# A change to a kernel

A Trainium2 kernel in raw Bass. Each change is traced through the code before it is run; then its result is given, and at the end why.

## The inputs

From the reference program:

~~~python
kernel_name = 'mk_seq_postln_d2_jaxref_r8_4fcd9f'
~~~

The reference program's inputs, by name, type and shape:

~~~text
L0_attn_x: float32 [4, 512, 128]
L0_attn_W_qkv: float32 [384, 128]
L0_attn_W_out: float32 [128, 128]
L0_ffn_shared_w1: float32 [512, 128]
L0_ffn_shared_w2: float32 [128, 512]
L0_ffn_experts_w1: float32 [8, 512, 128]
L0_ffn_experts_w2: float32 [8, 128, 512]
L0_ffn_gate_w: float32 [8, 128]
L1_attn_norm_w: float32 [128]
L1_attn_W_in: float32 [128, 512]
L1_attn_conv_w: float32 [256, 1, 4]
L1_attn_W_x: float32 [256, 96]
L1_attn_W_dt: float32 [64, 256]
L1_attn_b_dt: float32 [256]
L1_attn_A_log: float32 [256, 16]
L1_attn_D_param: float32 [256]
L1_attn_W_out: float32 [256, 128]
L1_ffn_w_router: float32 [128, 8]
L1_ffn_w_gate: float32 [8, 128, 512]
L1_ffn_w_up: float32 [8, 128, 512]
L1_ffn_w_down: float32 [8, 512, 128]
L1_ffn_ws_gate: float32 [128, 512]
L1_ffn_ws_up: float32 [128, 512]
L1_ffn_ws_down: float32 [512, 128]
~~~

## The kernel

This version passes the check below. Parts that the changes do not touch are left out, as marked.

~~~python
import numpy as np
import concourse.bass as bass
from concourse import mybir
from contextlib import ExitStack, contextmanager
F32 = mybir.dt.float32
BF16 = mybir.dt.bfloat16
I32 = mybir.dt.int32
U32 = mybir.dt.uint32
ALU = mybir.AluOpType
ACT = mybir.ActivationFunctionType
AXX = mybir.AxisListType.X
ds = bass.ds
P = 128
D = 128
NB = 4
S = 512
QT = S // P
T = NB * S
NT = T // P
NE = 8
HID = 512
HB = HID // P
ROUTED = (2 * T + NE * (P - 1)) // P
SLOTS = NT + ROUTED
ROWS = ROUTED * P
CLEAR = 3
XW = D + 2
BACK = 4 * T
EI = 256
EH = EI // P
NS = 16
KC = 4
DTR = 64
BC = 2 * NS
LN_EPS = 1e-5
RMS_EPS = 1e-6
SCALE = float(D) ** -0.5
NEVER = -3.0e38
class Steps:
    def __init__(self, eng, sem):
        self.eng, self.sem, self.n, self.marks = eng, sem, 0, 0
    def mark(self, ins):
        ins.then_inc(self.sem, 1)
        self.n = self.n + 1
        self.marks += 1
    def link(self, ins):
        self.mark(ins)
        self.eng.wait_ge(self.sem, self.n)
    @contextmanager
    def loop(self, lo, hi, per):
        base, before = self.n, self.marks
        with self.eng.Fori(0, hi - lo) as i:
            self.n = base + i * per
            yield i + lo
            assert self.marks - before == per, (self.marks - before, per)
        self.n = base + (hi - lo) * per
class Share:
    def __init__(self, sem, base):
        self.sem, self.base = sem, base
    def at(self, n):
        return self.sem, n + self.base
def build(nc, a, out):
    ctx = ExitStack()
    with ctx:
        def sb(name, shape, dt=F32):
            return ctx.enter_context(nc.sbuf_tensor(name, shape, dt))
        def sem(name):
            return ctx.enter_context(nc.semaphore(name))
        xs = [nc.dram_tensor(f"xs{l}", (ROWS, XW), F32).ap() for l in range(2)]
        xn_rows = nc.dram_tensor("xn_rows", (T, D), F32).ap()
        y_shared = nc.dram_tensor("y_shared", (T, D), F32).ap()
        y_choice = nc.dram_tensor("y_choice", (2 * T, D), F32).ap()
        x_all = sb("x_all", [P, NT * XW])
        ident = sb("ident", [P, P])
        ones = sb("ones", [P, P])
        before = sb("before", [P, P])
        wq = sb("wq", [P, D]); wk = sb("wk", [P, D]); wv = sb("wv", [P, D]); woT = sb("woT", [P, D])
        wqk = sb("wqk", [P, D]); wvo = sb("wvo", [P, D])
        gate = [sb(f"gate{l}", [P, NE]) for l in range(2)]
        w1 = sb("w1", [P, (NE + 1) * HID])
        w2 = sb("w2", [P, (NE + 1) * HID])
# ... lines 82 to 90 left out
        b_dt = sb("b_dt", [P, EH])
        a_log = sb("a_log", [P, EH * NS])
        a_neg = sb("a_neg", [P, EH * NS])
        d_par = sb("d_par", [P, EH])
        w_out = sb("w_out", [P, EH, D])
        diag = sb("diag", [P, EH * KC, P])
        sel = sb("sel", [3 * BC, BC * P], BF16)
        normed = sb("normed", [P, QT, D])
        normT = sb("normT", [P, S])
        pre = sb("pre", [P, QT, D])
        stats = sb("stats", [P, QT, 6])
        stats_n = sb("stats_n", [P, QT])
        mv = sb("mv", [P, QT, 2])
# ... lines 104 to 132 left out
        def area(at, *shape):
            n = int(np.prod(shape))
            v = work[:, at:at + n]
            if len(shape) == 2:
                v = v.rearrange("p (a b) -> p a b", a=shape[0])
            return v
# ... lines 139 to 157 left out
        res = area(9472, S)
        dA = [area(9984 + 1024 * k, EH, S) for k in range(2)]
        st, hc = ([wide[:, (2 * j + k) * EH * S:(2 * j + k + 1) * EH * S].rearrange("p (h t) -> p h t", h=EH)
                   for k in range(2)] for j in range(2))
        def halves_in(w, at):
            return w[:, at:at + EH * S].rearrange("p (h t) -> p h t", h=EH)
        dbu = [halves_in(w1, k * EH * S) for k in range(2)]
        yg = halves_in(w1, 2 * EH * S); one_w = halves_in(w1, 3 * EH * S)
        cc = [w2[:, k * S:(k + 1) * S] for k in range(2)]
        dts = w2[0:DTR, 2 * S:3 * S]
        hc += [halves_in(w2, (4 + k * EH) * S) for k in range(2)]
        d_diag = [wq, wk]
        hi = sb("hi", [3 * BC, S], BF16); mid = sb("mid", [3 * BC, S], BF16)
        parts = sb("parts", [3 * BC, S], BF16)
        ps = ctx.enter_context(nc.psum_tensor("ps", [P, 8, 512], F32))
        def bank(k, n=512):
            return ps[:, k, 0:n]
        def tile_of(ap, t):
            return ap[:, ds(t * D, D)]
        def x_tile(t):
            return x_all[:, ds(t * XW, D)]
        def x_seq(b):
            return x_all[:, ds(b * QT * XW, QT * XW)].rearrange("p (q w) -> p q w", w=XW)[:, :, 0:D]
        def tiles(ap):
            return ap.rearrange("p (q d) -> p q d", d=D)
        def layers(name, per_layer):
            s = sem(name)
            return [Share(s, l * per_layer) for l in range(2)]
        def fills(k):
            return (SLOTS - k + 3) // 4
        ld_x = sem("ld_x"); ld_gate = sem("ld_gate"); ld_att = sem("ld_att"); ld_f0 = sem("ld_f0"); ld_f1 = sem("ld_f1"); ld_ss = sem("ld_ss")
        zero_set = sem("zero_set"); xs_zeroed = sem("xs_zeroed")
        consts = sem("consts"); diag_set = sem("diag_set")
# ... lines 191 to 197 left out
        normed_set = layers("normed_set", NB); kept = layers("kept", NB)
        xs_stored = layers("xs_stored", 16 * NB)
# ... lines 200 to 222 left out
        a_set = sem("a_set"); ssq_set = sem("ssq_set"); rms_set = sem("rms_set"); xn_set = sem("xn_set")
        xn_ps = sem("xn_ps"); xnT_set = sem("xnT_set"); xi_ps = sem("xi_ps"); z_ps = sem("z_ps"); xi_set = sem("xi_set")
        conv_ps = sem("conv_ps"); conv_th = sem("conv_th"); z_th = sem("z_th"); xa_set = sem("xa_set")
        zs_set = sem("zs_set"); dtl_ps = sem("dtl_ps"); bc_ps = sem("bc_ps"); dts_set = sem("dts_set"); hi_set = sem("hi_set")
        parts_set = sem("parts_set"); dl_ps = sem("dl_ps"); soft_abs = sem("soft_abs"); soft_exp = sem("soft_exp")
        soft_ln = sem("soft_ln"); soft_fix = sem("soft_fix"); du_set = sem("du_set"); delta_set = sem("delta_set")
        b_ps = sem("b_ps"); c_ps = sem("c_ps"); dA_set = sem("dA_set"); cc_set = sem("cc_set")
        dbu_set = sem("dbu_set"); st_set = sem("st_set"); hc_set = sem("hc_set"); y_sum = sem("y_sum")
        yg_set = sem("yg_set"); o_ps = sem("o_ps"); o_added = sem("o_added")
        block = ctx.enter_context(nc.Block())
        LOOP_LO = NT + 4 + 1
        LOOP_TRIPS = (SLOTS - 2 - LOOP_LO) // 4
        COUNT_STEP, EGAP_STEP = -1, 1
        def slot_steps(loop, step):
            for i in range(-2, LOOP_LO):
                step(0, i)
            with loop as m:
                for k in range(4):
                    step(m, LOOP_LO + k)
            for i in range(LOOP_LO + 4 * LOOP_TRIPS, SLOTS + 1):
                step(0, i)
        before_ps, tiles_ps = (ps[:, 0, P + k * NT * NE:P + (k + 1) * NT * NE] for k in range(2))
        GROUPS = (((0, 1), (1, NB)), ((0, NB // 2), (NB // 2, NB)))
        def valid(i, n=SLOTS):
            return not isinstance(i, int) or 0 <= i < n
        ROUTE_STEPS = 9
        def wait_pos(eng, s, value):
            if isinstance(value, int) and value <= 0:
                return
            eng.wait_ge(*s.at(value))
        @block.sync
        def _(sp):
            def load_seq(b):
                if not isinstance(b, int):
                    sp.wait_ge(xbT_ps, b)
                sp.dma_start(xb, a["x"][ds(b * S, S), :].rearrange("(q p) d -> p q d", p=P)).then_inc(xb_loaded, 16)
            def load_weights(done, *pairs):
                for dst, name in pairs:
                    sp.dma_start(dst[:], a[name]).then_inc(done, 16)
            load_seq(0)
            load_weights(ld_att, (wq, "wq"), (wk, "wk"), (wv, "wv"), (woT, "woT"))
            load_weights(ld_gate, (gate[0], "gate0"), (gate[1], "gate1"))
            sp.dma_start(x_all[:].rearrange("p (t w) -> p t w", w=XW)[:, :, 0:D],
                         a["x"].rearrange("(t p) d -> p t d", p=P)).then_inc(ld_x, 16)
            with sp.Fori(1, NB) as b:
                load_seq(b)
            load_weights(ld_ss, (norm_w, "norm_w"), (w_in, "w_in"), (conv, "conv"), (w_dtl, "w_dtl"), (w_bc3, "w_bc3"),
                         (w_dt, "w_dt"), (b_dt, "b_dt"), (a_log, "a_log"), (d_par, "d_par"), (w_out, "w_out"))
            def moe(l):
                def keep_rows(b):
                    sp.wait_ge(*normed_set[l].at(b + 1))
                    sp.dma_start(xn_rows[ds(b * S, S), :].rearrange("(q p) d -> p q d", p=P),
                                 normed[:, :, :]).then_inc(xs_stored[l].sem, 16)
                def load(i, k, rows, w):
                    if not isinstance(i, int) or i >= 4:
                        sp.wait_ge(*xT_set[l].at(i - 3))
                    sp.dma_start(xin[k % 4][:, 0:w], rows).then_inc(xin_loaded[l][k % 4].sem, 16)
                def load_own(i, k):
                    load(i, k, xn_rows[ds(i * P, P), :], D)
                def load_routed(i, k):
                    load(i, k, xs[l][ds((i - NT) * P, P), :], XW)
                with sp.Fori(0, NB - 1) as b:
                    keep_rows(b)
                sp.wait_ge(*xs_stored[l].at(16 * (NB - 1)))
                for i in range(4):
                    load_own(i, i)
                keep_rows(NB - 1)
                sp.wait_ge(*xs_stored[l].at(16 * NB))
                with sp.Fori(0, (NT - 4) // 4) as m:
                    for k in range(4):
                        load_own(m * 4 + (k + 4), k)
                sp.wait_ge(*scattered[l].at(16 * 2 * NT))
                trips = ROUTED // 4
                with sp.Fori(0, trips) as m:
                    for k in range(4):
                        load_routed(m * 4 + (NT + k), k)
                for i in range(NT + 4 * trips, SLOTS):
                    load_routed(i, i)
                for k in range(4):
                    sp.wait_ge(*ys_stored[l][k].at(16 * NT // 4))
                    sp.wait_ge(*ys_sent[l][k].at(16 * (fills(k) - NT // 4)))
                for b in range(NB):
                    if b >= 2:
                        sp.wait_ge(*gathered[l][b % 2].at(b // 2 * 48))
                    for dst, src in ((shared, y_shared[b * S:(b + 1) * S, :]), (y_k[0], y_choice[b * S:(b + 1) * S, :]),
                                     (y_k[1], y_choice[T + b * S:T + (b + 1) * S, :])):
                        sp.dma_start(tiles(dst[:, b * S:(b + 1) * S]), src.rearrange("(q p) d -> p q d", p=P))\
                            .then_inc(gathered[l][b % 2].sem, 16)
            moe(0)
            load_weights(ld_f1, (wg, "wg"), (wu, "wu"), (wd, "wd"))
            moe(1)
            with sp.Fori(0, NB) as b:
                sp.wait_ge(*layer_out[1].at(b + 1))
                sp.dma_start(out[ds(b * S, S), :].rearrange("(q p) d -> p q d", p=P),
                             x_seq(b)).then_inc(out_stored, 16)
            sp.wait_ge(out_stored, 16 * NB)
        @block.tensor
        def _(pe):
            mm_ = nc.tensor.matmul
            tr = nc.tensor.transpose
            pe.wait_ge(ld_att, 64)
            mm_(bank(5, P), wq[:, :], wk[:, :], start=True, stop=True).then_inc(w_ps, 1)
            mm_(bank(6, P), wv[:, :], woT[:, :], start=True, stop=True).then_inc(w_ps, 1)
            pe.wait_ge(consts, 4)
            pe.wait_ge(w_set, 2)
            def project(b):
# ... lines 329 to 332 left out
                pe.wait_ge(xbT_set, b + 1)
                mm_(bank(5), wqk[:, :], xbT, start=True, stop=True).then_inc(qm_ps, 1)
                for q in range(QT):
                    last = mm_(ps[:, 6, q * P:(q + 1) * P], xbT[:, q * P:(q + 1) * P], wvo[:, :], start=True, stop=True)
                last.then_inc(v_ps, 1)
            def router(l, b):
                pe.wait_ge(*normed_set[l].at(b + 1))
                for q in range(QT):
                    last = tr(ps[:, 5, q * P:(q + 1) * P], normed[:, q, :], ident[:, :])
# ... lines 342 to 348 left out
            def attend(b, first, final):
                pe.wait_ge(qmT_set, b + 1)
                for q in range(QT):
                    mm_(bank(q), qmT[:, q * P:(q + 1) * P], xbT, start=True, stop=True).then_inc(scores_ps, 1)
                pe.wait_ge(v_set, b + 1)
                if not final:
                    project(b + 1)
                def turn(q):
                    pe.wait_ge(probs_set, b * QT + (q + 1))
                    if q > 0 or not first:
                        pe.wait_ge(pT_set, b * QT + q)
                    for k in range(QT):
                        last = tr(ps[:, 7, k * P:(k + 1) * P], probs[:, q, k * P:(k + 1) * P], ident[:, :])
                    last.then_inc(pT_ps, 1)
                def context(q):
                    pe.wait_ge(pT_set, b * QT + (q + 1))
                    if q == 0 and not first:
                        pe.wait_ge(ctx_added, b)
                    for k in range(QT):
                        last = mm_(ps[:, 4, q * P:(q + 1) * P], pT[q % 2][:, k * P:(k + 1) * P],
                                   tile_of(v_all, b * QT + k), start=(k == 0), stop=(k == QT - 1))
                    last.then_inc(ctx_ps, 1)
# ... lines 371 to 388 left out
                def counts():
                    pe.wait_ge(*mask_set[l].at(1))
                    pe.wait_ge(*xT_set[l].at(COUNT_STEP + 2))
                    flat = mask[:, :, :].rearrange("p t e -> p (t e)")
                    mm_(before_ps, before[:, :], flat, start=True, stop=True)
                    mm_(tiles_ps, ones[:, :], flat, start=True, stop=True).then_inc(count_ps[l].sem, 1)
                    pe.wait_ge(*counts_taken[l].at(1))
# ... lines 396 to 447 left out
            pe.wait_ge(diag_set, EH * KC + EH)
            pe.wait_ge(consts, 5)
            pe.wait_ge(a_set, 2)
            def turn_xn(x):
                pe.wait_ge(xn_set, x + 1)
                for q in range(QT):
                    last = tr(ps[:, 5, q * P:(q + 1) * P], xn[:, q, :], ident[:, :])
                last.then_inc(xn_ps, 1)
            def project_x(x):
                pe.wait_ge(xnT_set, x + 1)
                for h in range(EH):
                    mm_(bank(5 - h), w_in[:, h * P:(h + 1) * P], xnT, start=True, stop=True).then_inc(xi_ps, 1)
            def convolve(x, h, taps):
                if taps[0] == 0:
                    pe.wait_ge(xi_set, x * EH + (h + 1))
                for k in taps:
                    last = mm_(bank(5 - h), diag[:, h * KC + k, :], xi[:, h, k:k + S], start=(k == 0), stop=(k == KC - 1))
                if taps[-1] == KC - 1:
                    last.then_inc(conv_ps, 1)
            def project_dt_low(x):
                pe.wait_ge(xa_set, x * EH + EH)
                for h in range(EH):
                    last = mm_(ps[0:DTR, 5, :], w_dtl[:, h, :], xa[:, h, :], start=(h == 0), stop=(h == EH - 1))
                last.then_inc(dtl_ps, 1)
            def project_dt(x):
                pe.wait_ge(dts_set, x + 1)
                for h in range(EH):
                    last = mm_(bank(4 + h), w_dt[:, h * P:(h + 1) * P], dts, start=True, stop=True)
                last.then_inc(dl_ps, 1)
            def project_bc(x):
                for h in range(EH):
                    last = mm_(ps[0:3 * BC, 3, :], w_bc3[:, h, :], xa[:, h, :], start=(h == 0), stop=(h == EH - 1))
                last.then_inc(bc_ps, 1)
            def project_z(b):
                pe.wait_ge(soft_abs, b + 1)
                for h in range(EH):
                    mm_(bank(3 + h), w_in[:, EI + h * P:EI + (h + 1) * P], xnT, start=True, stop=True).then_inc(z_ps, 1)
            def project_out(b):
                for q in range(QT):
                    for h in range(EH):
                        last = mm_(ps[:, 3, q * P:(q + 1) * P], yg[:, h, q * P:(q + 1) * P], w_out[:, h, :],
                                   start=(h == 0), stop=(h == EH - 1))
                last.then_inc(o_ps, 1)
            def turn_normed(b):
                pe.wait_ge(*normed_set[1].at(b + 1))
                for q in range(QT):
                    last = tr(ps[:, 3, q * P:(q + 1) * P], normed[:, q, :], ident[:, :])
                last.then_inc(nT_ps[1].sem, 1)
            def route_out(b):
                pe.wait_ge(*nT_set[1].at(b + 1))
                for q in range(QT):
                    last = mm_(ps[:, 3, q * NE:(q + 1) * NE], normT[:, q * P:(q + 1) * P], gate[1][:, :],
                               start=True, stop=True)
                last.then_inc(logit_ps[1].sem, 1)
            def spread_b(n, j):
                if not isinstance(n, int) or n >= 2:
                    pe.wait_ge(dbu_set, n - 1)
                mm_(bank(j % 2), sel[:, j * P:(j + 1) * P], parts[:, :], start=True, stop=True).then_inc(b_ps, 1)
            def spread_c(n, j):
                if not isinstance(n, int) or n >= 1:
                    pe.wait_ge(cc_set, n)
                mm_(bank(2), sel[:, (j + NS) * P:(j + NS + 1) * P], parts[:, :], start=True, stop=True).then_inc(c_ps, 1)
            def add_up(n, j):
                pe.wait_ge(hc_set, n + 1)
                for h in range(EH):
                    last = mm_(bank(6 + h), ident[:, :], hc[j % 4][:, h, :], start=False, stop=(j == NS - 1))
                last.then_inc(y_sum, 1)
            def states(b, after, before):
                pe.wait_ge(parts_set, b + 1)
                spread_b(b * NS, 0)
                if after:
                    add_up(b * NS - 2, NS - 2)
                for j in range(NS):
                    if j < NS - 1:
                        spread_b(b * NS + (j + 1), j + 1)
                    spread_c(b * NS + j, j)
                    if j == 0:
                        project_z(b)
                        if after:
                            add_up(b * NS - 1, NS - 1)
                    if j == 1 and before:
                        turn_xn(b + 1)
                    if j == 2:
                        if after:
                            pe.wait_ge(yg_set, b)
                        for h in range(EH):
                            mm_(bank(6 + h), d_diag[h][:, :], xa[:, h, :], start=True, stop=False)
                    if j == 3:
                        pe.wait_ge(zs_set, b * EH + EH)
                        if before:
                            project_x(b + 1)
                        if after:
                            project_out(b - 1)
                    if after:
                        if j == 8:
                            turn_normed(b - 1)
                        if j == 9:
                            route_out(b - 1)
                    if before:
                        if j in (4, 5):
                            convolve(b + 1, 0, ((0, 1), (2, 3))[j - 4])
                        if j in (6, 7):
                            convolve(b + 1, 1, ((0, 1), (2, 3))[j - 6])
                        if j == 9:
                            project_dt_low(b + 1)
                        if j == 10:
                            project_dt(b + 1)
                        if j == 11:
                            if after:
                                pe.wait_ge(*logits_set[1].at(b))
                            project_bc(b + 1)
                    if j >= 2:
                        add_up(b * NS + (j - 2), j - 2)
# ... lines 561 to 579 left out
        def _(act):
            A = nc.scalar.activation
            steps = Steps(act, act_step)
            def cp(dst, src, **kw):
                return A(dst, src, ACT.Copy, **kw)
            act.wait_ge(w_ps, 1)
# ... lines 586 to 588 left out
            def project(b):
                act.wait_ge(xbT_ps, b + 1)
                cp(xbT, bank(6)).then_inc(xbT_set, 1)
            def values(b):
                act.wait_ge(v_ps, b + 1)
                cp(v_all[:, ds(b * S, S)], bank(6)).then_inc(v_set, 1)
            def router(l, b, k=5):
                act.wait_ge(*nT_ps[l].at(b + 1))
                cp(normT[:, :], bank(k)).then_inc(nT_set[l].sem, 1)
            def attend(b, first, final):
                def soften(q):
                    act.wait_ge(nmax_set, b * QT + (q + 1))
                    A(probs[:, q, :], bank(q), ACT.Exp, bias=nmx[:, q:q + 1], scale=SCALE,
                      accum_out=rs[:, q:q + 1]).then_inc(probs_set, 1)
# ... lines 603 to 623 left out
            def moe(l):
                def exp_gaps():
                    act.wait_ge(*gap_set[l].at(1))
                    A(egap[:, :], gap[:, :], ACT.Exp).then_inc(egap_set[l].sem, 1)
                    if l:
                        act.wait_ge(*gap_set[l].at(2))
                        A(sc[:, :, :], l2[:, :, :], ACT.Exp).then_inc(egap_set[l].sem, 1)
                def step(m, k):
                    i = m * 4 + k
                    h, t, y = i + 1, i, i - 1
                    if isinstance(m, int) and i == EGAP_STEP:
                        exp_gaps()
                    if valid(h):
                        p = (k + 1) % 2
                        act.wait_ge(*h_ps[l].at(h + 1))
                        wait_pos(act, hs_set[l], h - 1)
                        A(th[p], bank(4 + p), ACT.Tanh, scale=0.5).then_inc(th_set[l].sem, 1)
                    if valid(t):
                        p = k % 2
                        act.wait_ge(*hT_ps[l].at(t + 1))
                        wait_pos(act, y_ps[l], t - 1)
                        cp(hT[p], bank(2 + p)).then_inc(hT_set[l].sem, 1)
                    if valid(y):
                        q = (k - 1) % 4
                        act.wait_ge(*y_ps[l].at(y + 1))
                        if isinstance(y, int) and y < NT + 4:
                            wait_pos(act, ys_stored[l][q], y // 4 * 16)
                        else:
                            wait_pos(act, ys_sent[l][q], (m + ((k - 1) // 4 - NT // 4)) * 16)
                        A(yout[q][:, :], bank(1, D), ACT.Copy, scale=0.5).then_inc(yout_set[l].sem, 1)
                        if isinstance(y, int) and y < NT:
                            act.wait_ge(*yout_set[l].at(y + 1))
                            act.dma_start(y_shared[y * P:(y + 1) * P, :], yout[q][:, :]).then_inc(ys_stored[l][q].sem, 16)
                slot_steps(act.Fori(0, LOOP_TRIPS), step)
                if l:
                    for g in range(2):
                        deviate(l, g)
            def deviate(l, g):
                first, end = GROUPS[l][g]
                act.wait_ge(*var_set[l].at(g + 1))
                A(srt[:, first * QT:end * QT], all_mv[:, first * QT:end * QT, 1], ACT.Sqrt).then_inc(std_set[l].sem, 1)
            def squares(b):
                act.wait_ge(*layer_out[0].at(b + 1))
                for q in range(QT):
                    last = A(tile_of(shared, b * QT + q), x_tile(b * QT + q), ACT.Square, scale=D ** -0.5,
                             accum_out=ssq[:, b * QT + q:b * QT + q + 1])
                last.then_inc(ssq_set, 1)
# ... lines 671 to 673 left out
            def scale_rows(x):
                for q in range(QT):
                    last = A(xn[:, q, :], x_tile(x * QT + q), ACT.Copy, scale=rms[:, ds(x * QT + q, 1)])
                last.then_inc(xn_set, 1)
            def take_xnT(x):
                act.wait_ge(xn_ps, x + 1)
                A(xnT, bank(5), ACT.Copy, scale=norm_w[:, 0:1]).then_inc(xnT_set, 1)
            def take_xi(x):
                for h in range(EH):
                    act.wait_ge(xi_ps, x * EH + (h + 1))
                    cp(xi[:, h, KC - 1:KC - 1 + S], bank(5 - h)).then_inc(xi_set, 1)
            def tanh_conv(x, h):
                act.wait_ge(conv_ps, x * EH + (h + 1))
                A(u1[:, h, :], bank(5 - h), ACT.Tanh).then_inc(conv_th, 1)
            def take_dt_low(x):
                act.wait_ge(dtl_ps, x + 1)
                cp(dts, ps[0:DTR, 5, :]).then_inc(dts_set, 1)
            def soft_parts(x):
                act.wait_ge(dl_ps, x + 1)
# ... lines 693 to 696 left out
                    last = A(u3[:, h, :], bank(4 + h), ACT.Relu, bias=b_dt[:, h:h + 1])
                last.then_inc(soft_abs, 1)
                act.wait_ge(act_step, steps.n)
                A(u2, u1, ACT.Exp, scale=-1.0).then_inc(soft_exp, 1)
            def take_hi(x):
                act.wait_ge(bc_ps, x + 1)
                cp(hi[:, :], ps[0:3 * BC, 3, :]).then_inc(hi_set, 1)
            def soft_log(x):
                act.wait_ge(soft_exp, x + 1)
                A(u1, u2, ACT.Ln, bias=1.0).then_inc(soft_ln, 1)
            def tanh_z(b):
                for h in range(EH):
                    act.wait_ge(z_ps, b * EH + (h + 1))
                    A(u2[:, h, :], bank(3 + h), ACT.Tanh, scale=0.5).then_inc(z_th, 1)
            def keep(b):
                act.wait_ge(*normed_set[1].at(b + 1))
                cp(x_seq(b), normed[:, :, :]).then_inc(kept[1].sem, 1)
            def decay(n, j):
                if not isinstance(n, int) or n >= 2:
                    act.wait_ge(st_set, n - 1)
                for h in range(EH):
                    lo = 1 if h else 0
                    last = A(dA[j % 2][:, h, lo:S], delta[:, h, lo:S], ACT.Exp, scale=a_neg[:, j + h * NS:j + h * NS + 1])
                last.then_inc(dA_set, 1)
            def take_c(n, j):
                act.wait_ge(c_ps, n + 1)
                if not isinstance(n, int) or n >= 2:
                    act.wait_ge(hc_set, n - 1)
                cp(cc[j % 2], bank(2)).then_inc(cc_set, 1)
            def states(b, after, before):
                act.wait_ge(delta_set, b + 1)
                decay(b * NS, 0)
                for j in range(NS):
                    if j < NS - 1:
                        decay(b * NS + (j + 1), j + 1)
                    take_c(b * NS + j, j)
                    if j == 0 and before:
                        scale_rows(b + 1)
                    if j == 1:
                        tanh_z(b)
                    if after:
                        if j == 7:
                            keep(b - 1)
                        if j == 8:
                            router(1, b - 1, 3)
                    if before:
                        if j == 1:
                            take_xnT(b + 1)
                        if j == 3:
                            take_xi(b + 1)
                        if j == 5:
                            tanh_conv(b + 1, 0)
                        if j == 7:
                            tanh_conv(b + 1, 1)
                        if j == 9:
                            take_dt_low(b + 1)
                        if j == 10:
                            soft_parts(b + 1)
                        if j == 12:
                            take_hi(b + 1)
                        if j == 12:
                            soft_log(b + 1)
# ... lines 759 to 782 left out
        def _(dve):
            V = nc.vector
            steps = Steps(dve, dve_step)
            link = steps.link
            def take_qm(b):
                dve.wait_ge(qm_ps, b + 1)
                V.tensor_copy(qmT, bank(5)).then_inc(qmT_set, 1)
            def take_logits(l, b, k=6):
                dve.wait_ge(*logit_ps[l].at(b + 1))
                V.tensor_copy(logits[:].rearrange("p t e -> p (t e)")[:, ds(b * QT * NE, QT * NE)],
                              ps[:, k, 0:QT * NE]).then_inc(logits_set[l].sem, 1)
            def norm_stats(done):
                for q in range(QT):
                    steps.mark(V.bn_stats(stats[:, q, :], pre[:, q, :]))
                dve.wait_ge(dve_step, steps.n)
                V.tensor_copy(stats_n[:, :], stats[:, :, 0])
                for q in range(QT - 1):
                    V.bn_aggr(mv[:, q, :], stats[:, q, :])
                done(V.bn_aggr(mv[:, QT - 1, :], stats[:, QT - 1, :]))
            NORM_STEPS = QT
            def norm_apply(l, b):
                dve.wait_ge(*rstd_set[l].at(b + 1))
                for q in range(QT):
                    last = V.tensor_scalar(normed[:, q, :], pre[:, q, :], mv[:, q, 0:1], rstd[:, q:q + 1],
                                           ALU.subtract, ALU.mult)
                last.then_inc(normed_set[l].sem, 1)
            def reuse(l, b):
                dve.wait_ge(*xs_stored[l].at(b * 16 + 16))
                dve.wait_ge(*kept[l].at(b + 1))
# ... lines 812 to 821 left out
            ATT_NORM = NORM_STEPS
# ... lines 823 to 854 left out
                def over_e(ap):
                    return ap.unsqueeze(2).to_broadcast(tok_exp)
                def over_t(ap):
                    return ap.unsqueeze(1).to_broadcast(tok_exp)
# ... lines 859 to 985 left out
            def variances(l, g):
                first, end = GROUPS[l][g]
                dve.wait_ge(dve_step, steps.n)
                v = all_mv[:, first * QT:end * QT, 1]
                V.tensor_scalar(v, v, LN_EPS, None, ALU.add).then_inc(var_set[l].sem, 1)
            def norm_group(l, g):
                first, end = GROUPS[l][g]
                dve.wait_ge(*std_set[l].at(g + 1))
                link(V.reciprocal(inv[:, first * QT:end * QT], srt[:, first * QT:end * QT]))
                for b in range(first, end):
                    for t in range(b * QT, b * QT + QT):
                        last = V.tensor_scalar(x_tile(t), tile_of(shared, t), all_mv[:, t, 0:1], inv[:, t:t + 1],
                                               ALU.subtract, ALU.mult)
                    last.then_inc(layer_out[l].sem, 1)
# ... lines 1000 to 1007 left out
            def activate(x, h):
                dve.wait_ge(conv_th, x * EH + (h + 1))
                V.scalar_tensor_tensor(out=xa[:, h, :], in0=u1[:, h, :], scalar=1.0, in1=bank(5 - h),
                                       op0=ALU.add, op1=ALU.mult).then_inc(xa_set, 1)
            def one_plus(x):
                dve.wait_ge(soft_exp, x + 1)
                V.tensor_scalar(one_w, u2, 1.0, -1.0, ALU.add, ALU.add).then_inc(fix_mid, 1)
            def split_bc(x):
                dve.wait_ge(hi_set, x + 1)
                link(V.tensor_tensor(res[0:3 * BC, :], ps[0:3 * BC, 3, :], hi[:, :], ALU.subtract))
                link(V.tensor_copy(mid[:, :], res[0:3 * BC, :]))
            def soft_sum(x):
                dve.wait_ge(soft_ln, x + 1)
                link(V.tensor_tensor(u3, u3, u1, ALU.add))
            def hand_over(x):
                if not isinstance(x, int) or x > 0:
                    dve.wait_ge(c_ps, x * NS)
                V.tensor_copy(parts[0:BC, :], hi[0:BC, :])
                V.tensor_copy(parts[BC:2 * BC, :], mid[BC:2 * BC, :])
                V.tensor_tensor(parts[2 * BC:3 * BC, :], res[2 * BC:3 * BC, :], mid[2 * BC:3 * BC, :],
                                ALU.subtract).then_inc(parts_set, 1)
                dve.wait_ge(soft_fix, x + 1)
                if not isinstance(x, int) or x > 0:
                    dve.wait_ge(dA_set, x * NS)
                V.tensor_tensor(delta, u3, u2, ALU.add).then_inc(delta_set, 1)
            def weigh_input(x):
                dve.wait_ge(delta_set, x + 1)
                link(V.tensor_tensor(du, delta, xa, ALU.mult))
            def activate_z(b):
                if not isinstance(b, int) or b > 0:
                    dve.wait_ge(yg_set, b)
                for h in range(EH):
                    dve.wait_ge(z_th, b * EH + (h + 1))
                    V.scalar_tensor_tensor(out=zs[:, h, :], in0=u2[:, h, :], scalar=1.0, in1=bank(3 + h),
                                           op0=ALU.add, op1=ALU.mult).then_inc(zs_set, 1)
            def gate_sum(b):
                dve.wait_ge(y_sum, b * NS + NS)
                dve.wait_ge(zs_set, b * EH + EH)
                V.scalar_tensor_tensor(out=yg, in0=ps[:, 6:8, :], scalar=0.5, in1=zs,
                                       op0=ALU.mult, op1=ALU.mult).then_inc(yg_set, 1)
            def add_residual(b):
                dve.wait_ge(o_ps, b + 1)
                V.scalar_tensor_tensor(out=pre[:, :, :], in0=x_seq(b), scalar=2.0,
                                       in1=tiles(bank(3)), op0=ALU.mult, op1=ALU.add).then_inc(o_added, 1)
                dve.wait_ge(o_added, b + 1)
                norm_stats(lambda ins: ins.then_inc(stats_set[1].sem, 1))
            def state(n, j, between):
                dve.wait_ge(b_ps, n + 1)
                if not isinstance(n, int) or n >= 2:
                    dve.wait_ge(st_set, n - 1)
                V.tensor_tensor(dbu[j % 2], du, bank(j % 2).unsqueeze(1).to_broadcast([P, EH, S]), ALU.mult)\
                    .then_inc(dbu_set, 1)
                between()
                dve.wait_ge(dbu_set, n + 1)
                dve.wait_ge(dA_set, n + 1)
                if not isinstance(n, int) or n >= 2:
                    dve.wait_ge(hc_set, n - 1)
                V.tensor_tensor_scan(st[j % 2].rearrange("p h t -> p (h t)"),
                                     dA[j % 2].rearrange("p h t -> p (h t)"),
                                     dbu[j % 2].rearrange("p h t -> p (h t)"), 0.0,
                                     ALU.mult, ALU.add).then_inc(st_set, 1)
            def states(b, after, before):
                for j in range(NS):
                    def between():
                        if after:
                            if j == 1:
                                gate_sum(b - 1)
                            if j == 4:
                                add_residual(b - 1)
                            if j == 6:
                                if not isinstance(b, int) or b > 1:
                                    reuse(1, b - 2)
                                norm_apply(1, b - 1)
                            if j == 10:
                                take_logits(1, b - 1, 3)
                        if j == 2:
                            activate_z(b)
                        if before:
                            if j in (7, 9):
                                activate(b + 1, (j - 7) // 2)
                            if j == 12:
                                one_plus(b + 1)
                            if j == 13:
                                split_bc(b + 1)
                            if j == 14:
                                soft_sum(b + 1)
                            if j == 15:
                                hand_over(b + 1)
                    state(b * NS + j, j, between)
                if before:
                    weigh_input(b + 1)
# ... lines 1099 to 1124 left out
        def _(pool):
            G = nc.gpsimd
# ... lines 1127 to 1129 left out
            G.affine_select(out=ident[:, :], in_=ident[:, :], compare_op=ALU.not_equal, fill=1.0, base=0,
                            pattern=[[-1, P]], channel_multiplier=1).then_inc(consts, 1)
            G.memset(ones[:, :], 1.0).then_inc(consts, 1)
            pool.wait_ge(consts, 2)
            G.affine_select(out=before[:, :], in_=ones[:, :], compare_op=ALU.is_gt, fill=0.0, base=0,
                            pattern=[[1, P]], channel_multiplier=-1).then_inc(consts, 1)
            link(G.memset(half[:, :], -0.5))
            link(G.memset(eps[:, 0, :], LN_EPS))
            G.memset(eps[:, 1, :], RMS_EPS).then_inc(consts, 1)
            G.memset(zero, 0.0).then_inc(zero_set, 1)
            sel3 = sel[:].rearrange("r (j m) -> r j m", m=P)
            link(G.memset(sel[:], 0.0))
            for g in range(2):
                link(G.affine_select(out=sel3, in_=sel3, compare_op=ALU.not_equal, fill=1.0,
                                     base=-g * BC, pattern=[[-1, BC], [0, P]], channel_multiplier=1))
            G.affine_select(out=sel3, in_=sel3, compare_op=ALU.not_equal, fill=1.0,
                            base=-2 * BC, pattern=[[-1, BC], [0, P]], channel_multiplier=1).then_inc(consts, 1)
            G.iota(rank8i[:, :], pattern=[[-1, NE]], base=NE, channel_multiplier=0).then_inc(consts, 1)
            G.iota(tokeni[:, :], pattern=[[P, NT]], base=0, channel_multiplier=1).then_inc(consts, 1)
            G.iota(slot_rowi[:, :], pattern=[[P, ROUTED]], base=0, channel_multiplier=0).then_inc(consts, 1)
            def diagonals():
                pool.wait_ge(ld_ss, 160)
                link(G.tensor_scalar(conv[:, :, :], conv[:, :, :], 0.5, None, ALU.mult))
                for h in range(EH):
                    for k in range(KC):
                        G.tensor_scalar(diag[:, h * KC + k, :], ident[:, :], conv[:, h, k:k + 1], None, ALU.mult)\
                            .then_inc(diag_set, 1)
                    G.tensor_scalar(d_diag[h][:, :], ident[:, :], d_par[:, h:h + 1], None, ALU.mult)\
                        .then_inc(diag_set, 1)
            def inverse_std(l, b):
                pool.wait_ge(*stats_set[l].at(b + 1))
                link(G.tensor_tensor(mv[:, :, 1], mv[:, :, 1], eps[:, 0, 0:QT], ALU.add))
                G.tensor_tensor(rstd[:, :], mv[:, :, 1], half[:, 0:QT], ALU.pow).then_inc(rstd_set[l].sem, 1)
            def clear_rows(l, lo, hi):
                pool.dma_start(xs[l].rearrange("(p c) w -> p (c w)", p=P)[:, lo * XW:hi * XW],
                               zero[:, lo * XW:hi * XW]).then_inc(xs_zeroed, 16)
            def norm_attention():
                def one(b):
                    inverse_std(0, b)
                    pool.wait_ge(*normed_set[0].at(b + 1))
                    G.tensor_copy(x_seq(b), normed[:, :, :]).then_inc(kept[0].sem, 1)
                one(0)
                pool.wait_ge(zero_set, 1)
                clear_rows(0, 0, ROUTED)
                with steps.loop(1, NB, 1) as b:
                    one(b)
            def inverse_rms(g):
                first, end = GROUPS[0][g]
                own = slice(first * QT, end * QT)
                pool.wait_ge(ssq_set, end)
                G.tensor_tensor(ssq[:, own], ssq[:, own], eps[:, 1, own], ALU.add).then_inc(rms_mid, 1)
                pool.wait_ge(rms_mid, g + 1)
                G.tensor_tensor(rms[:, own], ssq[:, own], half[:, own], ALU.pow).then_inc(rms_set, 1)
            def lost_part(x):
                pool.wait_ge(soft_exp, x + 1)
                pool.wait_ge(fix_mid, x + 1)
                pool.wait_ge(soft_ln, x + 1)
                G.tensor_tensor(u2, u2, one_w, ALU.subtract).then_inc(soft_fix, 1)
            def states(b, after, before):
                for j in range(NS):
                    n = b * NS + j
                    pool.wait_ge(st_set, n + 1)
                    pool.wait_ge(cc_set, n + 1)
                    if not isinstance(n, int) or n >= 4:
                        pool.wait_ge(y_sum, n - 3)
                    G.tensor_tensor(hc[j % 4], st[j % 2],
                                    cc[j % 2].unsqueeze(1).to_broadcast([P, EH, S]), ALU.mult).then_inc(hc_set, 1)
                    if j == 4 and after:
                        inverse_std(1, b - 1)
                    if j == 13 and before:
                        lost_part(b + 1)
            def state_space():
                inverse_rms(0)
# ... lines 1203 to 1209 left out
            def moe(l):
                pool.wait_ge(*rows_set[l].at(1))
                pool.wait_ge(*kept[l].at(NB))
                pool.wait_ge(xs_zeroed, 16 * (1 + l * ROUTED // CLEAR))
                for t in range(NT):
                    for k in range(2):
                        G.indirect_dma_start(out=xs[l], out_offset=bass.IndirectOffsetOnAxis(ap=rows[k][:, t:t + 1], axis=0),
                                             in_=x_all[:, t * XW:(t + 1) * XW], in_offset=None).then_inc(scattered[l].sem, 16)
                if l == 0:
                    diagonals()
                for y in range(NT, SLOTS):
                    if l == 0 and (y - NT) % CLEAR == 0:
                        clear_rows(1, y - NT, y - NT + CLEAR)
                    pool.wait_ge(*yout_set[l].at(y + 1))
                    G.indirect_dma_start(out=y_choice, out_offset=bass.IndirectOffsetOnAxis(ap=dest[:, y:y + 1], axis=0),
                                         in_=yout[y % 4][:, :], in_offset=None, bounds_check=2 * T - 1,
                                         oob_is_err=False).then_inc(ys_sent[l][y % 4].sem, 16)
# ... lines 1227 to 1230 left out
def kernel(**inputs):
# ... lines 1232 to 1262 left out
    args = {k: nc.dram_tensor(f"in_{k}", v.shape, mybir.dt.from_np(v.dtype), kind="ExternalInput").ap()
            for k, v in put.items()}
    out = nc.dram_tensor("out", (T, D), F32, kind="ExternalOutput").ap()
# ... lines 1266 to 1269 left out
~~~

## The check

Each version is built for the chip and then run in the instruction-level simulator with its race detector on. The run must end, and the outputs must be finite and agree with the reference within bounds. A version can fail by a data race, a semaphore race, a deadlock, NaN or inf, wrong values, a read of memory that it has not written, or a refusal by the build. The simulator fills memory that was never written with NaN and refuses most reads of bytes that still belong to an earlier tile.

## Change 1, to the kernel above

~~~diff
--- before.py
+++ after.py
@@ -70,6 +70,7 @@
         xn_rows = nc.dram_tensor("xn_rows", (T, D), F32).ap()
         y_shared = nc.dram_tensor("y_shared", (T, D), F32).ap()
         y_choice = nc.dram_tensor("y_choice", (2 * T, D), F32).ap()
+        c_rows = nc.dram_tensor("c_rows", (NB * NS, S), F32).ap()
         x_all = sb("x_all", [P, NT * XW])
         ident = sb("ident", [P, P])
         ones = sb("ones", [P, P])
@@ -94,7 +95,8 @@
         d_par = sb("d_par", [P, EH])
         w_out = sb("w_out", [P, EH, D])
         diag = sb("diag", [P, EH * KC, P])
-        sel = sb("sel", [3 * BC, BC * P], BF16)
+        sel = sb("sel", [3 * BC, NS * P], BF16)
+        crow = sb("crow", [BC, S])
         normed = sb("normed", [P, QT, D])
         normT = sb("normT", [P, S])
         pre = sb("pre", [P, QT, D])
@@ -161,10 +163,9 @@
                    for k in range(2)] for j in range(2))
         def halves_in(w, at):
             return w[:, at:at + EH * S].rearrange("p (h t) -> p h t", h=EH)
-        dbu = [halves_in(w1, k * EH * S) for k in range(2)]
         yg = halves_in(w1, 2 * EH * S); one_w = halves_in(w1, 3 * EH * S)
-        cc = [w2[:, k * S:(k + 1) * S] for k in range(2)]
-        dts = w2[0:DTR, 2 * S:3 * S]
+        cc = [w2[:, k * S:(k + 1) * S] for k in range(4)]
+        dts = w1[0:DTR, 0:S]
         hc += [halves_in(w2, (4 + k * EH) * S) for k in range(2)]
         d_diag = [wq, wk]
         hi = sb("hi", [3 * BC, S], BF16); mid = sb("mid", [3 * BC, S], BF16)
@@ -172,6 +173,7 @@
         ps = ctx.enter_context(nc.psum_tensor("ps", [P, 8, 512], F32))
         def bank(k, n=512):
             return ps[:, k, 0:n]
+        dbu = ps[:, 1:3, :]
         def tile_of(ap, t):
             return ap[:, ds(t * D, D)]
         def x_tile(t):
@@ -226,7 +228,8 @@
         zs_set = sem("zs_set"); dtl_ps = sem("dtl_ps"); bc_ps = sem("bc_ps"); dts_set = sem("dts_set"); hi_set = sem("hi_set")
         parts_set = sem("parts_set"); dl_ps = sem("dl_ps"); soft_abs = sem("soft_abs"); soft_exp = sem("soft_exp")
         soft_ln = sem("soft_ln"); soft_fix = sem("soft_fix"); du_set = sem("du_set"); delta_set = sem("delta_set")
-        b_ps = sem("b_ps"); c_ps = sem("c_ps"); dA_set = sem("dA_set"); cc_set = sem("cc_set")
+        b_ps = sem("b_ps"); dA_set = sem("dA_set"); crow_set = sem("crow_set"); c_stored = sem("c_stored")
+        cc_loaded = [sem(f"cc_loaded{k}") for k in range(4)]
         dbu_set = sem("dbu_set"); st_set = sem("st_set"); hc_set = sem("hc_set"); y_sum = sem("y_sum")
         yg_set = sem("yg_set"); o_ps = sem("o_ps"); o_added = sem("o_added")
         block = ctx.enter_context(nc.Block())
@@ -268,11 +271,11 @@
                 load_seq(b)
             load_weights(ld_ss, (norm_w, "norm_w"), (w_in, "w_in"), (conv, "conv"), (w_dtl, "w_dtl"), (w_bc3, "w_bc3"),
                          (w_dt, "w_dt"), (b_dt, "b_dt"), (a_log, "a_log"), (d_par, "d_par"), (w_out, "w_out"))
+            def keep_rows(l, b):
+                sp.wait_ge(*normed_set[l].at(b + 1))
+                sp.dma_start(xn_rows[ds(b * S, S), :].rearrange("(q p) d -> p q d", p=P),
+                             normed[:, :, :]).then_inc(xs_stored[l].sem, 16)
             def moe(l):
-                def keep_rows(b):
-                    sp.wait_ge(*normed_set[l].at(b + 1))
-                    sp.dma_start(xn_rows[ds(b * S, S), :].rearrange("(q p) d -> p q d", p=P),
-                                 normed[:, :, :]).then_inc(xs_stored[l].sem, 16)
                 def load(i, k, rows, w):
                     if not isinstance(i, int) or i >= 4:
                         sp.wait_ge(*xT_set[l].at(i - 3))
@@ -281,12 +284,13 @@
                     load(i, k, xn_rows[ds(i * P, P), :], D)
                 def load_routed(i, k):
                     load(i, k, xs[l][ds((i - NT) * P, P), :], XW)
-                with sp.Fori(0, NB - 1) as b:
-                    keep_rows(b)
+                if l == 0:
+                    with sp.Fori(0, NB - 1) as b:
+                        keep_rows(0, b)
                 sp.wait_ge(*xs_stored[l].at(16 * (NB - 1)))
                 for i in range(4):
                     load_own(i, i)
-                keep_rows(NB - 1)
+                keep_rows(l, NB - 1)
                 sp.wait_ge(*xs_stored[l].at(16 * NB))
                 with sp.Fori(0, (NT - 4) // 4) as m:
                     for k in range(4):
@@ -310,6 +314,19 @@
                             .then_inc(gathered[l][b % 2].sem, 16)
             moe(0)
             load_weights(ld_f1, (wg, "wg"), (wu, "wu"), (wd, "wd"))
+            def spread_c(b):
+                sp.wait_ge(crow_set, b + 1)
+                sp.dma_start(c_rows[b * NS:(b + 1) * NS, :], crow[NS:BC, :]).then_inc(c_stored, 16)
+                sp.wait_ge(c_stored, b * 16 + 16)
+                for j in range(NS):
+                    n = b * NS + j
+                    if b > 0 and j == 10:
+                        keep_rows(1, b - 1)
+                    if n >= 4:
+                        sp.wait_ge(hc_set, n - 3)
+                    sp.dma_start(cc[j % 4], c_rows[n:n + 1, :].to_broadcast([P, S])).then_inc(cc_loaded[j % 4], 16)
+            for b in range(NB):
+                spread_c(b)
             moe(1)
             with sp.Fori(0, NB) as b:
                 sp.wait_ge(*layer_out[1].at(b + 1))
@@ -500,13 +517,9 @@
                                start=True, stop=True)
                 last.then_inc(logit_ps[1].sem, 1)
             def spread_b(n, j):
-                if not isinstance(n, int) or n >= 2:
-                    pe.wait_ge(dbu_set, n - 1)
-                mm_(bank(j % 2), sel[:, j * P:(j + 1) * P], parts[:, :], start=True, stop=True).then_inc(b_ps, 1)
-            def spread_c(n, j):
                 if not isinstance(n, int) or n >= 1:
-                    pe.wait_ge(cc_set, n)
-                mm_(bank(2), sel[:, (j + NS) * P:(j + NS + 1) * P], parts[:, :], start=True, stop=True).then_inc(c_ps, 1)
+                    pe.wait_ge(dbu_set, n)
+                mm_(bank(0), sel[:, j * P:(j + 1) * P], parts[:, :], start=True, stop=True).then_inc(b_ps, 1)
             def add_up(n, j):
                 pe.wait_ge(hc_set, n + 1)
                 for h in range(EH):
@@ -520,7 +533,6 @@
                 for j in range(NS):
                     if j < NS - 1:
                         spread_b(b * NS + (j + 1), j + 1)
-                    spread_c(b * NS + j, j)
                     if j == 0:
                         project_z(b)
                         if after:
@@ -700,6 +712,9 @@
                 A(u2, u1, ACT.Exp, scale=-1.0).then_inc(soft_exp, 1)
             def take_hi(x):
                 act.wait_ge(bc_ps, x + 1)
+                if not isinstance(x, int) or x > 0:
+                    act.wait_ge(c_stored, x * 16)
+                cp(crow[:, :], ps[0:BC, 3, :]).then_inc(crow_set, 1)
                 cp(hi[:, :], ps[0:3 * BC, 3, :]).then_inc(hi_set, 1)
             def soft_log(x):
                 act.wait_ge(soft_exp, x + 1)
@@ -718,18 +733,12 @@
                     lo = 1 if h else 0
                     last = A(dA[j % 2][:, h, lo:S], delta[:, h, lo:S], ACT.Exp, scale=a_neg[:, j + h * NS:j + h * NS + 1])
                 last.then_inc(dA_set, 1)
-            def take_c(n, j):
-                act.wait_ge(c_ps, n + 1)
-                if not isinstance(n, int) or n >= 2:
-                    act.wait_ge(hc_set, n - 1)
-                cp(cc[j % 2], bank(2)).then_inc(cc_set, 1)
             def states(b, after, before):
                 act.wait_ge(delta_set, b + 1)
                 decay(b * NS, 0)
                 for j in range(NS):
                     if j < NS - 1:
                         decay(b * NS + (j + 1), j + 1)
-                    take_c(b * NS + j, j)
                     if j == 0 and before:
                         scale_rows(b + 1)
                     if j == 1:
@@ -1021,7 +1030,7 @@
                 link(V.tensor_tensor(u3, u3, u1, ALU.add))
             def hand_over(x):
                 if not isinstance(x, int) or x > 0:
-                    dve.wait_ge(c_ps, x * NS)
+                    dve.wait_ge(b_ps, x * NS)
                 V.tensor_copy(parts[0:BC, :], hi[0:BC, :])
                 V.tensor_copy(parts[BC:2 * BC, :], mid[BC:2 * BC, :])
                 V.tensor_tensor(parts[2 * BC:3 * BC, :], res[2 * BC:3 * BC, :], mid[2 * BC:3 * BC, :],
@@ -1053,9 +1062,9 @@
                 norm_stats(lambda ins: ins.then_inc(stats_set[1].sem, 1))
             def state(n, j, between):
                 dve.wait_ge(b_ps, n + 1)
-                if not isinstance(n, int) or n >= 2:
-                    dve.wait_ge(st_set, n - 1)
-                V.tensor_tensor(dbu[j % 2], du, bank(j % 2).unsqueeze(1).to_broadcast([P, EH, S]), ALU.mult)\
+                if not isinstance(n, int) or n >= 1:
+                    dve.wait_ge(st_set, n)
+                V.tensor_tensor(dbu, du, bank(0).unsqueeze(1).to_broadcast([P, EH, S]), ALU.mult)\
                     .then_inc(dbu_set, 1)
                 between()
                 dve.wait_ge(dbu_set, n + 1)
@@ -1064,7 +1073,7 @@
                     dve.wait_ge(hc_set, n - 1)
                 V.tensor_tensor_scan(st[j % 2].rearrange("p h t -> p (h t)"),
                                      dA[j % 2].rearrange("p h t -> p (h t)"),
-                                     dbu[j % 2].rearrange("p h t -> p (h t)"), 0.0,
+                                     dbu.rearrange("p h t -> p (h t)"), 0.0,
                                      ALU.mult, ALU.add).then_inc(st_set, 1)
             def states(b, after, before):
                 for j in range(NS):
@@ -1141,9 +1150,9 @@
             link(G.memset(sel[:], 0.0))
             for g in range(2):
                 link(G.affine_select(out=sel3, in_=sel3, compare_op=ALU.not_equal, fill=1.0,
-                                     base=-g * BC, pattern=[[-1, BC], [0, P]], channel_multiplier=1))
+                                     base=-g * BC, pattern=[[-1, NS], [0, P]], channel_multiplier=1))
             G.affine_select(out=sel3, in_=sel3, compare_op=ALU.not_equal, fill=1.0,
-                            base=-2 * BC, pattern=[[-1, BC], [0, P]], channel_multiplier=1).then_inc(consts, 1)
+                            base=-2 * BC, pattern=[[-1, NS], [0, P]], channel_multiplier=1).then_inc(consts, 1)
             G.iota(rank8i[:, :], pattern=[[-1, NE]], base=NE, channel_multiplier=0).then_inc(consts, 1)
             G.iota(tokeni[:, :], pattern=[[P, NT]], base=0, channel_multiplier=1).then_inc(consts, 1)
             G.iota(slot_rowi[:, :], pattern=[[P, ROUTED]], base=0, channel_multiplier=0).then_inc(consts, 1)
@@ -1189,11 +1198,11 @@
                 for j in range(NS):
                     n = b * NS + j
                     pool.wait_ge(st_set, n + 1)
-                    pool.wait_ge(cc_set, n + 1)
+                    pool.wait_ge(cc_loaded[j % 4], b * (16 * NS // 4) + 16 * (j // 4 + 1))
                     if not isinstance(n, int) or n >= 4:
                         pool.wait_ge(y_sum, n - 3)
                     G.tensor_tensor(hc[j % 4], st[j % 2],
-                                    cc[j % 2].unsqueeze(1).to_broadcast([P, EH, S]), ALU.mult).then_inc(hc_set, 1)
+                                    cc[j % 4].unsqueeze(1).to_broadcast([P, EH, S]), ALU.mult).then_inc(hc_set, 1)
                     if j == 4 and after:
                         inverse_std(1, b - 1)
                     if j == 13 and before:
~~~

### Trace

**1. The diff in order.**
- DRAM `c_rows` (64 × 512) is new. `sel` shrinks to 16·P columns, and `crow` [32, 512] is new.
- The two SBUF `dbu` buffers become one, `ps[:, 1:3, :]` (banks 1 and 2).
- `cc` grows to four slots, w2[0:2048]. `dts` moves from w2[1024:1536] to w1[0:64, 0:512].
- `c_ps` and `cc_set` go. `crow_set`, `c_stored` and four `cc_loaded` arrive.
- SP: `keep_rows` takes `l`. A new `spread_c(b)` stores C rows, then loads broadcasts, with `keep_rows(1, b - 1)` at j = 10. `moe(1)` keeps only the last `keep_rows`.
- PE: `spread_b` always uses bank 0 and waits `dbu_set` n. The C matmul goes.
- ACT: `take_hi` also fills `crow`. `take_c` goes.
- DVE: `hand_over` waits `b_ps`. `state` uses the one PSUM `dbu`.
- Pool: `sel3` patterns have NS columns. `hc` waits `cc_loaded` and reads `cc[j % 4]`.

**2. Space and names.** `sel` falls from 8192 to 4096 bytes per partition, `crow` adds 2048, so SBUF use falls. Space and names aside, semaphores rise by a net four (two out, six in); the total cannot be formed, but the growth is small.

**3. `sel` contents.** The row for g, j is p = 32g + j with `base=-g * BC` and j in 0..15. Rows j, j+32 and j+64 are the three parts of B_j. `sel[:, j*P:(j+1)*P]` reaches column 2047, the last. `link` and the `consts` counts are unchanged.

**4. Does `crow` hold C?** The old C selector was column j + NS, meaning rows 16 + j, 48 + j and 80 + j. The three row groups therefore repeat one 32-row block with C at 16..31, and `crow[NS:BC, :]` is those rows in fp32. ACT reading PSUM into SBUF at partition 0 is legal. The exact copy replaces a three-part sum, so precision does not drop.

**5. `crow` and `c_rows` ordering.** SP waits `crow_set` b+1, stores, then waits `c_stored` 16(b+1) before any load, so the DRAM read follows the landed write. The Trainium skill's DMA page asks for exactly that full-count wait. ACT refills `crow` for x only after `c_stored` 16x: x = 1 waits 16, x = 3 waits 48. Only one store is in flight at a time.

**6. `cc` slots.** n = 0..3 load without a wait. n = 4 waits `hc_set` 1, so hc(0) has read slot 0. n = 63 waits 60, so hc(59) is done with slot 3. Pool's wait at b = 0, j = 0 is 16; at b = 2, j = 5 it is 128 + 32 = 160 on slot 1, whose tenth load is n = 37. At the end it is 192 + 64 = 256. A slot's next load starts only after Pool consumed the last one, so two DMAs never fill one semaphore's count together.

**7. New bytes.** Slots 2 and 3 cover w2[1024:2048]; `hc[2]` starts at 2048. `dts` sits where `dbu[0]` was and no printed name now uses it. `yg` starts at 2048 and `one_w` at 3072. The next `take_dt_low` waits `dtl_ps`, which PE gives after the earlier `project_dt`. Does layer 0's expert work still read w1 or w2? `crow_set` and `dtl_ps` follow from state-space inputs that need `layer_out[0]`, after SP has waited for all expert outputs. The prologue is partly left out, but `one_w` and the old `dts` rested on the same chain.

**8. PSUM operands.** The product has `du` in SBUF and bank 0 as its only PSUM input, with fp32 output. The scan has `dA` in SBUF and `dbu` as its only PSUM input. The PSUM page's limit of one PSUM tensor input and 4-byte writes for VectorE is met. `ps[:, 1:3, :]` flattens to 1024 contiguous elements.

**9. PSUM order.** Bank 0: `spread_b(n)` waits `dbu_set` n, so product n−1 has read it. DVE waits `b_ps` n+1. Banks 1 and 2: product n waits `st_set` n, so scan n−1 has read them, and scan n waits `dbu_set` n+1. The other state-space work printed uses banks 3 to 7. On leaving, `add_up(63)` needs `hc_set` 64, hence scan 63, before PE can go on to layer 1's banks.

**10. Waits lost with `spread_c` and `take_c`.** Was one of them guarding something else?
- `parts`: its only PE readers are now `spread_b`, covered by `b_ps` 16x.
- Bank 3: `project_z` follows `parts_set`, hence `split_bc`. The new `crow` copy precedes the `hi` copy on ACT, a strict FIFO engine, and `hi_set` releases DVE.
- `xnT`: rewritten after `xn_ps`, which comes after `project_z(b)` on PE.
- `u2`: `tanh_z` follows `delta_set`.
- `dA`: `decay` keeps its `st_set` wait.

**11. Deadlock, PE against DVE.** With m = 16b, PE at j waits for product m+j, which comes before DVE's `between` at j and after that of j−1. So work in `between(j)` may need PE stages up to j−1, or stage j past its spread.
- `gate_sum` at 1 needs `add_up(m-1)` from PE j = 0.
- `activate_z` at 2 needs `project_z`, PE j = 0.
- `add_residual` at 4 needs PE j = 3.
- `activate` at 7 and 9 needs PE j = 5 and 7.
- PE j = 9 then waits `xa_set` from `between(9)`, for which product 9 is already done.
- `take_logits` at 10 needs PE j = 9, `split_bc` at 13 needs PE j = 11.
- `hand_over` at 15 needs the spread at PE j = 14, which needs product 14.

No cycle appears.

**12. Deadlock, SP.** At j = 10, SP waits `normed_set[1]` for b−1, made by DVE at j = 6. Broadcasts 0..9 were already issued and Pool's `inverse_std` is at j = 4, so DVE gets there. `reuse(1, b - 2)` needs the store issued in `spread_c(b - 1)`. The epilogue's reuse of block 2 is served by `spread_c(3)`. `moe(1)` then waits 48 (layer base aside), matching three stores, and stores the fourth. `xn_rows` is overwritten only after layer 0's loads, since `moe(0)` finished its waits.

**13. DMA broadcast.** `c_rows[n:n+1, :].to_broadcast([P, S])` repeats a DRAM source, which the DMA rules permit, into 128 rows of 2 KiB. The destination is contiguous and at partition 0.

**14. Weighing.** The riskiest new access is the single PSUM `dbu`, closed by `dve.wait_ge(st_set, n)`. Next is SP's mid-stream `keep_rows`, closed by the ten broadcasts already ahead of it. The residual doubt lies in left-out aliases of w2[1536:2048] and in the state-space prologue. The forecast is a pass.

Verdict before the run: it passes the check (chance of passing: 82 in 100).

### Result

The version passed the check. It also gave the right result on a Trainium2 chip.

## Why change 1 passed

A near version deadlocked:

~~~text
DeadlockException: Deadlock detected!
simulate(): machine quiescent with 25 timeline(s) still parked — deadlock:
  Core 0: DVE waits for SP, SP waits for PL, PL waits for DVE.
  The program has branches, so an instruction said to be still to come may never run.
  Core 0: DVE is stuck at I-5613 (EventSemaphore, just before kernel.py:812): xs_stored (Sem133) is 64 and must be >= 80. SP I-402 (DMACopy, kernel.py:277) would add 16, but comes 28 instructions after I-342, where SP is stuck; 1 more instruction would add to it.
  Core 0: SP is stuck at I-342 (DMACopy, kernel.py:324): hc_set (Sem210) is 38 and must be >= 39. PL I-6867 (TensorTensor, kernel.py:1201) adds 1 on each pass of its l
~~~

From that version to this one:

~~~diff
--- before.py
+++ after.py
@@ -272,9 +272,9 @@
             load_weights(ld_ss, (norm_w, "norm_w"), (w_in, "w_in"), (conv, "conv"), (w_dtl, "w_dtl"), (w_bc3, "w_bc3"),
                          (w_dt, "w_dt"), (b_dt, "b_dt"), (a_log, "a_log"), (d_par, "d_par"), (w_out, "w_out"))
+            def keep_rows(l, b):
+                sp.wait_ge(*normed_set[l].at(b + 1))
+                sp.dma_start(xn_rows[ds(b * S, S), :].rearrange("(q p) d -> p q d", p=P),
+                             normed[:, :, :]).then_inc(xs_stored[l].sem, 16)
             def moe(l):
-                def keep_rows(b):
-                    sp.wait_ge(*normed_set[l].at(b + 1))
-                    sp.dma_start(xn_rows[ds(b * S, S), :].rearrange("(q p) d -> p q d", p=P),
-                                 normed[:, :, :]).then_inc(xs_stored[l].sem, 16)
                 def load(i, k, rows, w):
                     if not isinstance(i, int) or i >= 4:
@@ -285,10 +285,11 @@
                 def load_routed(i, k):
                     load(i, k, xs[l][ds((i - NT) * P, P), :], XW)
-                with sp.Fori(0, NB - 1) as b:
-                    keep_rows(b)
+                if l == 0:
+                    with sp.Fori(0, NB - 1) as b:
+                        keep_rows(0, b)
                 sp.wait_ge(*xs_stored[l].at(16 * (NB - 1)))
                 for i in range(4):
                     load_own(i, i)
-                keep_rows(NB - 1)
+                keep_rows(l, NB - 1)
                 sp.wait_ge(*xs_stored[l].at(16 * NB))
                 with sp.Fori(0, (NT - 4) // 4) as m:
@@ -320,4 +321,6 @@
                 for j in range(NS):
                     n = b * NS + j
+                    if b > 0 and j == 10:
+                        keep_rows(1, b - 1)
                     if n >= 4:
                         sp.wait_ge(hc_set, n - 3)
~~~

The easiest place to break was SP's in-order stream: it feeds `cc` to Pool and also stores normed rows that DVE's `reuse` awaits. `keep_rows(1, b - 1)` at `j == 10` in `spread_c` keeps it right. `normed` for block b−1 comes from DVE's `norm_apply` at j = 6. Ahead of that store SP issues broadcasts 0 to 9 of block b, whose waits need no scan past j = 5, so DVE and Pool reach that point without anything that SP issues after it. The store then precedes `reuse(1, b - 2)` one block later.

The near version left those stores in `moe(1)`, after all of `spread_c`. Its message matches that code. DVE at b = 2, j = 6 needs `xs_stored` 80 (base 64 + 16) and has 64, so scan 38 is not issued. Pool has 38 products and waits for that scan. SP, loading n = 42, needs `hc_set` 39. The store SP still owes comes 28 instructions later: DVE waits for SP, SP for Pool, Pool for DVE.

The deciding rule, from the code and the message: an engine's stream may not put an increment behind a wait that depends on it. In the kernel before the change, `take_c` on ACT filled `cc`, so SP had no such wait before its stores.

The trace in hindsight. The forecast was right. Step 12 decided it: it traced SP's mid-stream wait to DVE j = 6 and found that `reuse(1, b - 2)` is met by the store in `spread_c(b - 1)`, the very order that the near version lacked. Recounted: 160 is slot 1's tenth load (n = 37), the last count is 256, and three stores give 48. Step 9's exit to layer 1 and step 7's prologue rested partly on left-out lines. Step 14 ranked PSUM `dbu` above `keep_rows`, though the near run shows the latter to be the place that broke. The pass, on the chip too, shows no harm from the doubts about w2 aliases and the prologue.

To carry over. When a queue that already stores results is also given a paced stream of loads, check that each store another engine awaits is issued before the first load whose wait depends on that engine getting past its wait for the store.
